# A change to a kernel

A Trainium2 kernel in Tile. Each change is traced through the code before it is run; then its result is given, and at the end why.

## The inputs

From the reference program:

~~~python
kernel_name = 'mk_decoder_preln_d1_seqx_r4_2af991'
~~~

The reference program's inputs, by name, type and shape:

~~~text
x: float32 [4, 512, 512]
ctx_2048: float32 [4, 64, 512]
L0_attn_Wq: float32 [2048, 512]
L0_attn_Wk: float32 [2048, 512]
L0_attn_Wv: float32 [2048, 512]
L0_attn_Wa: float32 [16, 512]
L0_attn_Wb: float32 [16, 512]
L0_attn_Wg: float32 [2048, 512]
L0_attn_Wo: float32 [512, 2048]
L0_attn_cw_q: float32 [2048, 4]
L0_attn_cb_q: float32 [2048]
L0_attn_cw_k: float32 [2048, 4]
L0_attn_cb_k: float32 [2048]
L0_attn_cw_v: float32 [2048, 4]
L0_attn_cb_v: float32 [2048]
L0_attn_A_log: float32 [16]
L0_attn_dt_bias: float32 [16]
L0_attn_norm_w: float32 [2048]
L0_xattn_Wq: float32 [512, 512]
L0_xattn_bq: float32 [512]
L0_xattn_Wkv: float32 [512, 1024]
L0_xattn_bkv: float32 [1024]
L0_xattn_Wp: float32 [512, 512]
L0_xattn_bp: float32 [512]
L0_ffn_ln1_w: float32 [512]
L0_ffn_ln2_w: float32 [512]
L0_ffn_wq: float32 [512, 2048]
L0_ffn_wk: float32 [512, 512]
L0_ffn_wv: float32 [512, 512]
L0_ffn_wo: float32 [2048, 512]
L0_ffn_qnorm_w: float32 [2048]
L0_ffn_knorm_w: float32 [512]
L0_ffn_router_w: float32 [512, 8]
L0_ffn_router_bias: float32 [8]
L0_ffn_wg: float32 [8, 512, 256]
L0_ffn_wu: float32 [8, 512, 256]
L0_ffn_wd: float32 [8, 256, 512]
~~~

## The kernel

This version passes the check below. Parts that the changes do not touch are left out, as marked.

~~~python
from contextlib import ExitStack
import numpy as np
import concourse.bass as bass
import concourse.tile as tile
from concourse import mybir
from concourse._compat import with_exitstack
F32 = mybir.dt.float32
AF = mybir.ActivationFunctionType
ALU = mybir.AluOpType
AX = mybir.AxisListType
PSUM = bass.MemoryType.PSUM
DRAM = bass.MemoryType.DRAM
P = 128
B, S, D = 4, 512, 512
NT = B * S // P
TB = S // P
KD = D // P
H1 = 16
HG = 2
NHG = H1 // HG
VD = H1 * P
M = 256
H2, HD2 = 16, 32
MAGIC = 1.5 * 2.0**23
H3, KV3, RD = 16, 4, 64
# ... lines 26 to 28 left out
C_ID, C_CAUSAL, C_ROPE, C_RANK, N_TAB = 0, 1, 2, 6, 7
def _tables():
    ta, t = np.zeros((P, N_TAB_A, P), np.float32), np.zeros((P, N_TAB, P), np.float32)
    r, c = np.arange(P)[:, None], np.arange(P)[None, :]
# ... lines 33 to 36 left out
    ta[:, C_INV : C_INV + 8] = np.eye(32, dtype=np.float32).reshape(1, 8, P)
    ta[:, C_ID4 : C_ID4 + 4] = (r == c)[:, None, :]
    t[:, C_CAUSAL] = np.where(c <= r, 0.0, MASKED)
    inv = (np.float32(1.0) / np.float32(1e6) ** (np.arange(0, RD, 2, dtype=np.float32) / np.float32(RD))).astype(np.float32)
    ang = (np.arange(S, dtype=np.float32)[:, None] * inv[None, :]).astype(np.float32)
    cos, sin = np.cos(ang), np.sin(ang)
    rope = np.concatenate([cos, cos, -sin, sin], axis=1).reshape(TB, P, P)
    t[:, C_ROPE : C_ROPE + TB] = rope.transpose(1, 0, 2)
    t[:, C_RANK, :NE] = np.arange(NE, 0, -1)
    return ta, t
def row(ap, shape):
    return ap.partition_broadcast(shape[0])
@with_exitstack
def decoder(ctx: ExitStack, tc: tile.TileContext, a: dict, out: bass.AP):
    nc = tc.nc
    x_t = a["x"].rearrange("(i p) d -> p i d", p=P)
    out_t = out.rearrange("(i p) d -> p i d", p=P)
    const = ctx.enter_context(tc.tile_pool(name="const", bufs=1))
    tab = const.tile([P, N_TAB, P], F32, name="tab")
    nc.sync.dma_start(tab, a["tables"])
    ident = tab[:, C_ID, :]
    mhalf = const.tile([P, 64], F32, name="mhalf")
    nc.vector.memset(mhalf, -0.5)
    def over(ap, n):
        return ap.unsqueeze(1).to_broadcast([P, n, ap.shape[1]])
    def along(ap, n):
        return ap.unsqueeze(2).to_broadcast([P, ap.shape[1], n])
    def rsqrt(dst, src, pool, add=0.0, mul=1.0):
        n = src.shape[1]
        t = pool.tile([P, 64], F32, name="rsq")
        nc.vector.tensor_scalar(t[:, :n], src, mul, add, ALU.mult, ALU.add)
        nc.gpsimd.tensor_tensor(dst, t[:, :n], mhalf[:, :n], ALU.pow)
    def layernorm(dst, src, pool):
        n = src.shape[1]
        mv = pool.tile([P, 4, 2], F32, name="ln_mv")
        for i in range(n):
            st = pool.tile([P, 6], F32, name="ln_st")
            nc.vector.bn_stats(st, src[:, i, :])
            nc.vector.bn_aggr(mv[:, i, :], st)
        rs = pool.tile([P, 4], F32, name="ln_rs")
# ... lines 77 to 82 stand in the diff
        keep = st.enter_context(tc.tile_pool(name="a_keep", bufs=1))
        wp = st.enter_context(tc.tile_pool(name="a_w", bufs=1))
        seq = st.enter_context(tc.tile_pool(name="a_seq", bufs=2))
        live = st.enter_context(tc.tile_pool(name="a_live", bufs=6))
        w2 = st.enter_context(tc.tile_pool(name="a_2", bufs=2))
        small = st.enter_context(tc.tile_pool(name="a_small", bufs=4))
        p_b = st.enter_context(tc.tile_pool(name="a_pb", bufs=4, space=PSUM))
        p_s = st.enter_context(tc.tile_pool(name="a_ps", bufs=2, space=PSUM))
        p_o = st.enter_context(tc.tile_pool(name="a_po", bufs=1, space=PSUM))
        tab_a = keep.tile([P, C_INV, P], F32, name="tab_a")
        nc.sync.dma_start(tab_a, a["a_tables"][:, 0:C_INV, :])
        up, ones1 = tab_a[:, C_UP, :], tab_a[:, C_ONE, 0:1]
        id4 = tab_a[:, C_ID4 : C_ID4 + 4, :].rearrange("p a b -> p (a b)")
        pp = keep.tile([P, 256], F32, name="pp")
        nc.sync.dma_start(pp, a["a_chan"])
        cw = pp[:, 0:192].rearrange("p (m h j) -> p m h j", m=3, h=H1)
        cb = pp[:, 192:240].rearrange("p (m h) -> p m h", m=3)
        nw = pp[:, 240:256]
        wab = keep.tile([P, KD, 32], F32, name="wab")
        nc.sync.dma_start(wab, a["a_wab"])
        dtb = keep.tile([P, H1], F32, name="dtb")
        nc.sync.dma_start(dtb, row(a["a_dt"], [P, H1]))
        alog = keep.tile([P, H1], F32, name="alog")
        nc.sync.dma_start(alog, row(a["a_alog"], [P, H1]))
        nc.scalar.activation(alog, alog, AF.Exp)
# ... lines 108 to 110 left out
        at_d = [dram.tile([HG * TB, CH], F32, name=f"at_d{n}") for n in range(SLOTS)]
        inv_d = [[dram.tile([HG * TB, CH], F32, name=f"{k}_d{n}") for k in "tx"] for n in range(2)]
        g_d = dram.tile([B, 2, H1 * TB, P], F32, name="g_d")
        r_d = [dram.tile([HG * TB, P], F32, name=f"r_d{n}") for n in range(SLOTS)]
        with tc.tile_pool(name="a_zero", bufs=1) as zp:
            zero = zp.tile([P, CH // P], F32, name="zero")
            nc.gpsimd.memset(zero, 0.0)
            for t in inv_d:
                for d in t:
                    nc.sync.dma_start(d.rearrange("c (p x) -> p c x", p=P), over(zero, HG * TB))
        elim = [keep.tile([2 * HG * TB * 4] + s, F32, name=n) for n, s in (("iA", [32, 32]), ("iT", [32, 32]), ("iW", [256]))]
        Yd = [keep.tile([P, TB, 64], F32, name=f"Y{n}") for n in range(2)]
# ... lines 123 to 131 left out
        def scale(dst, src, by, p):
            for c in range(TB):
                nc.scalar.activation(dst[:, c, :], src[:, c, :], AF.Identity, scale=by[:, p * TB + c : p * TB + c + 1])
        seqs = {}
        def prologue(b):
            x = []
            for c in range(TB):
                t = w2.tile([P, D], F32, name="x_in")
                nc.sync.dma_start(t, x_t[:, b * TB + c, :])
                x.append(t)
                if c % 2:
                    yield
                layernorm(t.unsqueeze(1), t.unsqueeze(1), small)
                if c == 0:
                    xnT = seq.tile([P, KD, S], F32, name="xnT")
                tp = p_b.tile([P, KD, P], F32, name="pb")
                for kd in range(KD):
                    nc.tensor.transpose(tp[:, kd, :], t[:, kd * P : (kd + 1) * P], ident)
                nc.scalar.copy(xnT[:, :, c * P : (c + 1) * P], tp)
                yield
            pab = p_b.tile([P, TB, 32], F32, name="pb")
            for c in range(TB):
                for kd in range(KD):
                    nc.tensor.matmul(pab[:, c, :], xnT[:, kd, c * P : (c + 1) * P], wab[:, kd, :], start=kd == 0, stop=kd == KD - 1)
            g_a, lg, beta, gam, ngam, gend, gall = (seq.tile([P, H1, TB], F32, name=n) for n in ("g_a", "lg", "beta", "gam", "ngam", "gend", "gall"))
            nc.scalar.activation(beta, pab[:, :, 16:32].rearrange("p i h -> p h i"), AF.Sigmoid)
            nc.vector.tensor_tensor(g_a, pab[:, :, 0:16].rearrange("p i h -> p h i"), along(dtb, TB), ALU.add)
# ... lines 159 to 178 left out
            pg = p_b.tile([P, 3, H1 * TB], F32, name="pb")
# ... lines 180 to 199 left out
            tp = p_b.tile([H1 * TB, 2, P], F32, name="pb")
# ... lines 201 to 217 left out
        def conv(b, hg, p, m, wt, dst):
            h = hg * HG + p
            xnT = seqs[b][0]
            pj = p_b.tile([P, S], F32, name="pb")
# ... lines 222 to 239 left out
        def stage1(m):
# ... lines 241 to 243 left out
            wk, wq = weights.pop((m, 1)), weights.pop((m, 0))
            def rows(n):
# ... lines 246 to 252 left out
            kT, kt = [], []
            ss = small.tile([P, HG * TB], F32, name="ss", bufs=2)
            for p in range(HG):
                t = live.tile([P, S], F32, name="kT")
# ... lines 257 to 261 left out
                tp = p_b.tile([P, TB, P], F32, name="pb")
# ... lines 263 to 286 left out
            for p in range(HG):
                scale(em[p], em[p], ee, p)
                pk = p_b.tile([P, TB, P], F32, name="pb")
# ... lines 290 to 292 left out
                at = w2.tile([P, TB, P], F32, name="at")
# ... lines 294 to 299 left out
            for p in range(HG):
# ... lines 301 to 309 left out
                pq = p_b.tile([P, TB, P], F32, name="pb")
# ... lines 311 to 318 left out
            pss = p_b.tile([P, HG * TB], F32, name="pb")
# ... lines 320 to 322 left out
            rq = small.tile([P, HG * TB], F32, name="rq", bufs=3)
# ... lines 324 to 369 left out
                x = w2.tile([P, TB, P], F32, name="X", bufs=4)
# ... lines 371 to 376 left out
        def stage2_values(m):
            b, hg = divmod(m, NHG)
            nr, rq = keys[m][4:]
            wv, wg = weights.pop((m, 2)), weights.pop((m, 3))
            tp = p_b.tile([HG * TB, P], F32, name="pb")
# ... lines 382 to 385 left out
            v_, gs = [], []
# ... lines 387 to 389 left out
                tp = p_b.tile([P, TB, P], F32, name="pb")
# ... lines 391 to 398 left out
                g = w2.tile([P, S], F32, name="gs", bufs=3)
# ... lines 400 to 408 left out
        def stage3(m):
            b, hg = divmod(m, NHG)
            xnT, beta, gam, ngam, gend, gall = seqs[b]
            kT, kd_, qg, pt, _, _ = keys.pop(m)
            Ts, Xs, ats = inverses.pop(m)
            v_, gs = pairs.pop(m)
            for p in range(HG):
                py = p_b.tile([P, TB, 64], F32, name="pb")
# ... lines 417 to 422 left out
                pt_ = p_b.tile([P, TB, 32], F32, name="pb")
                for c in range(TB):
                    nc.tensor.matmul(pt_[0:32, c, :], Xs[p][:, c, 32:64], Yd[p][:, c, 0:32], start=True, stop=True)
                px = p_b.tile([P, TB, 64], F32, name="pb")
# ... lines 427 to 434 left out
                py = p_b.tile([P, TB, 64], F32, name="pb")
# ... lines 436 to 442 left out
                px = p_b.tile([P, TB, 64], F32, name="pb")
# ... lines 444 to 454 left out
            po = [p_o.tile([P, TB, P], F32, name=f"po{p}") for p in range(HG)]
            for c in range(TB):
                cs = slice(c * P, (c + 1) * P)
                rs = []
                for p in range(HG):
# ... lines 460 to 463 left out
                    pk = p_s.tile([P, P], F32, name="ps")
                    nc.tensor.matmul(pk, kT[p][:, cs], st_[p], start=True, stop=True)
                    r = small.tile([P, P], F32, name="r", bufs=3)
                    nc.vector.scalar_tensor_tensor(r, pk, ngam[:, h, c : c + 1], v_[p][:, c, :], ALU.mult, ALU.add)
                    rs.append(r)
# ... lines 469 to 471 left out
                for p in range(HG):
                    pu = p_s.tile([P, P], F32, name="ps")
                    nc.tensor.matmul(pu, Xs[p][:, c, :], rs[p], start=True, stop=True)
                    u = small.tile([P, P], F32, name="u", bufs=4)
                    nc.scalar.copy(u, pu)
                    us.append(u)
                yield
                nst = list(st_)
                for p in range(HG):
                    h = hg * HG + p
                    if c < TB - 1:
                        pn = p_s.tile([P, P], F32, name="ps")
                        nc.tensor.matmul(pn, kd_[p][:, c, :], us[p], start=True, stop=True)
                        s_ = small.tile([P, P], F32, name="state", bufs=4)
                        if c == 0:
                            nc.scalar.copy(s_, pn)
# ... lines 488 to 490 left out
                for p in range(HG):
                    nc.tensor.matmul(po[p][:, c, :], us[p], pt[p][:, c, :], start=True, stop=c == 0)
                    if c > 0:
                        nc.tensor.matmul(po[p][:, c, :], st_[p], qg[p][:, cs], start=False, stop=True)
# ... lines 495 to 497 left out
            if hg == 0:
                acc[b] = w2.tile([P, S], F32, name="acc", bufs=1)
            for p in range(HG):
                o_ = w2.tile([P, S], F32, name="og", bufs=2)
                nc.vector.scalar_tensor_tensor(o_, chunks(po[p]), nw[:, hg * HG + p : hg * HG + p + 1], gs[p], ALU.mult, ALU.mult)
                og.append(o_)
            for p in range(HG):
                sq = w2.tile([P, S], F32, name="cv", bufs=5)
                nc.vector.tensor_tensor(sq, chunks(po[p]), rb[p], ALU.mult)
# ... lines 507 to 513 left out
        def output(m):
            b, hg = divmod(m, NHG)
            og = outs.pop(m)
            wot = wp.tile([P, HG, D], F32, name="wot", bufs=2)
            nc.sync.dma_start(wot, a["a_wo"][hg])
            for c in range(TB):
                pw = p_b.tile([P, D], F32, name="pb")
                for p in range(HG):
                    nc.tensor.matmul(pw, og[p][:, c * P : (c + 1) * P], wot[:, p, :], start=p == 0, stop=p == HG - 1)
                if hg == 0:
                    xa[c] = w2.tile([P, D], F32, name="xa", bufs=4)
                    nc.vector.tensor_copy(xa[c], pw)
                else:
                    nc.vector.tensor_tensor(xa[c], pw, xa[c], ALU.add)
                yield
            if hg == NHG - 1:
                pq = p_b.tile([P, TB], F32, name="pb")
                for c in range(TB):
                    nc.tensor.matmul(pq[:, c : c + 1], acc[b][:, c * P : (c + 1) * P], ones1, start=True, stop=True)
                rs = small.tile([P, TB], F32, name="a_rs")
                rsqrt(rs, pq, small, add=1e-6, mul=1.0 / VD)
                yield
                for c in range(TB):
                    xr = w2.tile([P, D], F32, name="x_in")
                    nc.sync.dma_start(xr, x_t[:, b * TB + c, :])
# ... lines 539 to 557 stand in the diff
        run(turns((stage2_inverse(0), 2), (stage1(1), 1)), stage2_values(0))
        for m in range(NP):
            rest = []
            if m:
                rest.append((output(m - 1), 1))
            if m + 2 < NP:
                if (m + 2) % NHG == 0:
                    assert (m + 2) // NHG in seqs
                rest.append((stage1(m + 2), 2))
            if m + 1 < NP:
                rest.append((stage2_values(m + 1), 1))
                rest.append((stage2_inverse(m + 1), 2))
            if (m + 4) % NHG == 0 and (m + 4) // NHG < B:
                rest.append((prologue((m + 4) // NHG), 1))
            rest = turns(*rest)
            for _ in stage3(m):
# ... lines 574 to 623 stand in the diff
            s = small.tile([P, H2], F32, name="fq_s")
            r = small.tile([P, H2], F32, name="fq_r")
            v = src.rearrange("p (n w) -> p n w", n=n)
            o = dst.rearrange("p (n w) -> p n w", n=n)
            nc.vector.tensor_reduce(s[:, :n], v, AX.X, ALU.max, apply_absolute_value=True)
            nc.vector.tensor_scalar(s[:, :n], s[:, :n], 1.0 / 127.0, 1e-8, ALU.mult, ALU.max)
            nc.vector.reciprocal(r[:, :n], s[:, :n])
            nc.vector.tensor_tensor(o, v, along(r[:, :n], width), ALU.mult)
            nc.vector.tensor_scalar(dst, dst, MAGIC, MAGIC, ALU.add, ALU.subtract)
            nc.vector.tensor_scalar(dst, dst, 127.0, -127.0, ALU.min, ALU.max)
            nc.gpsimd.tensor_tensor(o, o, along(s[:, :n], width), ALU.mult)
        ctxT = w1.tile([P, KD, M], F32, name="ctxT")
# ... lines 636 to 645 stand in the diff
            nc.vector.tensor_tensor(k, pk, bk, ALU.add)
# ... lines 647 to 655 stand in the diff
            nc.vector.tensor_scalar(v[:, :M], pv[:, :M], bv[:, c : c + 1], None, ALU.add)
            vq = w2.tile([P, D], F32, name="qq")
            quantised(vq[:, :M], v[:, :M], 1, M)
# ... lines 659 to 749 stand in the diff
            nc.scalar.activation(junk, src, AF.Square, accum_out=ss)
            r = small.tile([P, 1], F32, name="rms_r")
# ... lines 752 to 866 stand in the diff
        small = st.enter_context(tc.tile_pool(name="d_small", bufs=4))
        p_b = st.enter_context(tc.tile_pool(name="d_pb", bufs=2, space=PSUM))
        p_o = st.enter_context(tc.tile_pool(name="d_po", bufs=3, space=PSUM))
        ln2 = keep.tile([P, D], F32, name="ln2")
        nc.sync.dma_start(ln2, row(a["d_ln2"], [P, D]))
        rw = keep.tile([P, KD, NE], F32, name="rw")
        nc.sync.dma_start(rw, a["d_rw"].rearrange("(k p) e -> p k e", p=P))
        rb = keep.tile([P, NE], F32, name="rb")
        nc.sync.dma_start(rb, row(a["d_rb"], [P, NE]))
        def expert(e):
            wg = w2.tile([P, KD, NI], F32, name="wg")
            nc.sync.dma_start(wg, a["d_wg"][e].rearrange("(k p) c -> p k c", p=P))
            wu = w2.tile([P, KD, NI], F32, name="wu")
            nc.sync.dma_start(wu, a["d_wu"][e].rearrange("(k p) c -> p k c", p=P))
# ... lines 881 to 886 stand in the diff
        ss = keep.tile([P, NT], F32, name="ss")
        for i in range(NT):
            junk = w2.tile([P, D], F32, name="junk")
            nc.scalar.activation(junk, xs[:, i, :], AF.Square, accum_out=ss[:, i : i + 1])
        rr = keep.tile([P, NT], F32, name="rr")
        rsqrt(rr, ss, small, add=1e-6, mul=1.0 / D)
        for i in range(NT):
            h = w2.tile([P, D], F32, name="h")
            nc.vector.scalar_tensor_tensor(h, xs[:, i, :], rr[:, i : i + 1], ln2, ALU.mult, ALU.mult)
            tp = p_b.tile([P, KD, P], F32, name="pb")
            for kd in range(KD):
                nc.tensor.transpose(tp[:, kd, :], h[:, kd * P : (kd + 1) * P], ident)
            nc.scalar.copy(hT[:, :, i * P : (i + 1) * P], tp)
            for kd in range(KD):
                nc.tensor.matmul(plog[:, i, :], hT[:, kd, i * P : (i + 1) * P], rw[:, kd, :], start=kd == 0, stop=kd == KD - 1)
            x2 = w2.tile([P, D], F32, name="x2")
            nc.sync.dma_start(x2, x2d[i])
            nc.gpsimd.tensor_tensor(xs[:, i, :], xs[:, i, :], x2, ALU.add)
        sig = keep.tile([P, NT, NE], F32, name="sig")
        nc.scalar.activation(sig, plog, AF.Sigmoid)
        key = keep.tile([P, NT, NE], F32, name="key")
        nc.vector.tensor_tensor(key, sig, over(rb, NT), ALU.add)
        comb = keep.tile([P, NT, NE], F32, name="comb")
        hot = keep.tile([P, NT, NE], F32, name="hot")
        m = keep.tile([P, NT], F32, name="m")
        for n in range(2):
            nc.vector.tensor_reduce(m, key, AX.X, ALU.max)
            nc.vector.tensor_tensor(hot, key, along(m, NE), ALU.is_equal)
            nc.vector.tensor_tensor(hot, hot, over(tab[:, C_RANK, 0:NE], NT), ALU.mult)
            nc.vector.tensor_reduce(m, hot, AX.X, ALU.max)
            nc.vector.tensor_tensor(hot, hot, along(m, NE), ALU.is_equal)
# ... lines 918 to 923 left out
        nc.vector.tensor_reduce(m, comb, AX.X, ALU.add)
        nc.vector.reciprocal(m, m)
        nc.vector.tensor_tensor(comb, comb, along(m, NE), ALU.mult)
        for e in range(NE):
# ... lines 928 to 930 left out
            for b in range(B):
                act = w2.tile([P, NI // P, S], F32, name="act")
                for ic in range(NI // P):
                    pg, pu = (p_b.tile([P, S], F32, name=n) for n in ("pg", "pu"))
                    for w, pp_ in ((wg, pg), (wu, pu)):
                        for kd in range(KD):
                            nc.tensor.matmul(pp_, w[:, kd, ic * P : (ic + 1) * P], hT[:, kd, b * S : (b + 1) * S], start=kd == 0, stop=kd == KD - 1)
                    sg = w2.tile([P, S], F32, name="sg")
# ... lines 939 to 941 left out
                for c in range(TB):
                    i = b * TB + c
                    po = p_o.tile([P, D], F32, name="po", bufs=1)
                    for ic in range(NI // P):
                        nc.tensor.matmul(po, act[:, ic, c * P : (c + 1) * P], wd[:, ic, :], start=ic == 0, stop=ic == NI // P - 1)
                    nc.vector.scalar_tensor_tensor(xs[:, i, :], po, comb[:, i, e : e + 1], xs[:, i, :], ALU.mult, ALU.add)
                    if e == NE - 1:
                        nc.sync.dma_start(out_t[:, i, :], xs[:, i, :])
_OUT = (B, S, D)
def _layouts(i):
    def A(v):
        return np.ascontiguousarray(np.asarray(v))
    ta, t = _tables()
    d = {"tables": t, "a_tables": ta, "x": A(i["x"]).reshape(B * S, D)}
    w = np.stack([A(i[f"L0_attn_W{c}"]) for c in "qkvg"])
    d["a_w"] = A(w.reshape(4, NHG, HG * P, KD, P).transpose(1, 4, 0, 3, 2))
    d["a_wo"] = A(A(i["L0_attn_Wo"]).T.reshape(NHG, HG, P, D).transpose(0, 2, 1, 3))
    ab = np.concatenate([A(i["L0_attn_Wa"]), A(i["L0_attn_Wb"])])
    d["a_wab"] = A(ab.reshape(32, KD, P).transpose(2, 1, 0))
    cw = np.stack([A(i[f"L0_attn_cw_{c}"]) for c in "qkv"]).reshape(3, H1, P, 4)
# ... lines 962 to 970 left out
    d.update(b_wq=i["L0_xattn_Wq"], b_wkv=i["L0_xattn_Wkv"], b_wp=i["L0_xattn_Wp"], b_bq=i["L0_xattn_bq"], b_bp=i["L0_xattn_bp"])
    d.update(b_bk=bkv[:D], b_bv=bkv[D:].reshape(KD, P).T)
    f = {n: i[f"L0_ffn_{n}"] for n in ("wq", "wk", "wv", "wo", "qnorm_w", "knorm_w", "ln1_w", "ln2_w", "router_w", "router_bias", "wg", "wu", "wd")}
    d.update(c_wq=f["wq"], c_wk=f["wk"], c_wv=f["wv"], c_wo=f["wo"], c_qn=f["qnorm_w"], c_kn=f["knorm_w"], c_ln1=f["ln1_w"])
    d.update(d_ln2=f["ln2_w"], d_rw=f["router_w"], d_rb=f["router_bias"], d_wg=f["wg"], d_wu=f["wu"], d_wd=f["wd"])
# ... lines 976 to 993 left out
~~~

## The check

Each version is built for the chip and then run in the instruction-level simulator with its race detector on. The run must end, and the outputs must be finite and agree with the reference within bounds. A version can fail by a data race, a semaphore race, a deadlock, NaN or inf, wrong values, a read of memory that it has not written, or a refusal by the build. The simulator fills memory that was never written with NaN and refuses most reads of bytes that still belong to an earlier tile. Tile gives a tile its slot at its first write; tiles of one tag take their slots in the order in which the code first writes them, while other ready work may be reordered; a deadlock over slots is found when the kernel is built. The race detector takes semaphore waits and drains, with what follows from them, as order. Queue order serves between TensorE's matmuls and transposes, except in the row-tile case below; on another engine it does not order a compute instruction's write after an earlier compute instruction's read, whatever the distance. It also counts as data races, when nothing orders them, two engines on one PSUM bank and 32-partition quadrant, reads included; two matmuls from different row tiles of one tiling mode into one bank and quadrant; and two Pool instructions in which different Q7 cores both read or both write the same 16 partitions, the cores being counted from each operand's start partition. A wait on an engine's compute instruction covers its earlier compute instructions. Most reads of SBUF or PSUM bytes last written under another tensor's name are refused, padding included.

## Change 1, to the kernel above

~~~diff
--- before.py
+++ after.py
@@ -77,6 +77,19 @@
         rsqrt(rs[:, :n], mv[:, :n, 1], pool, add=1e-5)
         for i in range(n):
             nc.vector.tensor_scalar(dst[:, i, :], src[:, i, :], mv[:, i, 0:1], rs[:, i : i + 1], ALU.subtract, ALU.mult)
+    def run(*gs):
+        for g in gs:
+            for _ in g:
+                pass
+    def turns(*gs):
+        gs = [(g, n) for g, n in gs if g is not None]
+        while gs:
+            left = []
+            for g, n in gs:
+                if all(next(g, gs) is not gs for _ in range(n)):
+                    left.append((g, n))
+            gs = left
+            yield
     dram = ctx.enter_context(tc.tile_pool(name="dram", bufs=1, space=DRAM))
     x1d = dram.tile([NT, P, D], F32, name="x1d")
     with ExitStack() as st:
@@ -539,19 +552,6 @@
                     nc.vector.scalar_tensor_tensor(xr, xa[c], rs[:, c : c + 1], xr, ALU.mult, ALU.add)
                     nc.sync.dma_start(x1d[b * TB + c], xr)
                     yield
-        def run(*gs):
-            for g in gs:
-                for _ in g:
-                    pass
-        def turns(*gs):
-            gs = [(g, n) for g, n in gs if g is not None]
-            while gs:
-                left = []
-                for g, n in gs:
-                    if all(next(g, gs) is not gs for _ in range(n)):
-                        left.append((g, n))
-                gs = left
-                yield
         NP = B * NHG
         load_weights(0, 1, 0, 2, 3)
         run(prologue(0), stage1(0))
@@ -574,50 +574,39 @@
                 next(rest, None)
             run(rest)
         run(output(NP - 1))
-    stream = ctx.enter_context(tc.tile_pool(name="stream", bufs=1))
-    xs = stream.tile([P, NT, D], F32, name="xs")
-    for i in range(NT):
-        nc.sync.dma_start(xs[:, i, :], x1d[i])
-    cw_st = ctx.enter_context(ExitStack())
-    wc = cw_st.enter_context(tc.tile_pool(name="c_w", bufs=1))
-    c_wq = wc.tile([P, KD, H3 * P], F32, name="c_wq")
-    c_wk = wc.tile([P, KD, KV3 * P], F32, name="c_wk")
-    c_wv = wc.tile([P, KD, KV3 * P], F32, name="c_wv")
-    c_wo = wc.tile([P, H3, D], F32, name="c_wo")
     x2d = dram.tile([NT, P, D], F32, name="x2d")
+    x3d = dram.tile([NT, P, D], F32, name="x3d")
     with ExitStack() as st:
         keep = st.enter_context(tc.tile_pool(name="b_keep", bufs=1))
         small = st.enter_context(tc.tile_pool(name="b_small", bufs=4))
+        p_b = st.enter_context(tc.tile_pool(name="b_pb", bufs=3, space=PSUM))
+        p_s = st.enter_context(tc.tile_pool(name="b_ps", bufs=2, space=PSUM))
+        p_1 = st.enter_context(tc.tile_pool(name="b_p1", bufs=1, space=PSUM))
         prep = st.enter_context(ExitStack())
         w1 = prep.enter_context(tc.tile_pool(name="b_1", bufs=1))
         w2 = prep.enter_context(tc.tile_pool(name="b_prep", bufs=2))
-        p_s = st.enter_context(tc.tile_pool(name="b_ps", bufs=1, space=PSUM))
-        p_b = st.enter_context(tc.tile_pool(name="b_pb", bufs=2, space=PSUM))
-        p_o = st.enter_context(tc.tile_pool(name="b_po", bufs=1, space=PSUM))
-        p_a = st.enter_context(tc.tile_pool(name="b_pa", bufs=1, space=PSUM))
         wkv = w1.tile([P, KD, 2 * D], F32, name="wkv")
         ctx_s = w1.tile([P, 2, D], F32, name="ctx_s")
         nc.sync.dma_start(ctx_s, a["ctx"].rearrange("(k p) d -> p k d", p=P))
         nc.sync.dma_start(wkv, a["b_wkv"].rearrange("(k p) c -> p k c", p=P))
+        bk = w1.tile([P, D], F32, name="bk")
+        nc.sync.dma_start(bk, row(a["b_bk"], [P, D]))
+        bv = w1.tile([P, KD], F32, name="bv")
+        nc.sync.dma_start(bv, a["b_bv"])
         wq = keep.tile([P, KD, D], F32, name="wq")
         nc.sync.dma_start(wq, a["b_wq"].rearrange("(k p) c -> p k c", p=P))
         wpj = keep.tile([P, KD, D], F32, name="wpj")
         nc.sync.dma_start(wpj, a["b_wp"].rearrange("(k p) c -> p k c", p=P))
-        bq = keep.tile([P, D], F32, name="bq")
-        nc.sync.dma_start(bq, row(a["b_bq"], [P, D]))
-        bk = keep.tile([P, D], F32, name="bk")
-        nc.sync.dma_start(bk, row(a["b_bk"], [P, D]))
-        bp = keep.tile([P, D], F32, name="bp")
-        nc.sync.dma_start(bp, row(a["b_bp"], [P, D]))
-        bv = keep.tile([P, KD], F32, name="bv")
-        nc.sync.dma_start(bv, a["b_bv"])
-        for t, n in ((c_wq, "c_wq"), (c_wk, "c_wk"), (c_wv, "c_wv"), (c_wo, "c_wo")):
-            nc.sync.dma_start(t, a[n].rearrange("(k p) c -> p k c", p=P))
-        def transposed(src, pool, name):
+        rows = {}
+        for n, src, w in (("bq", "b_bq", D), ("bp", "b_bp", D), ("ln1", "c_ln1", D), ("qw", "c_qn", H3 * P), ("kw", "c_kn", KV3 * P)):
+            rows[n] = keep.tile([P, w], F32, name=n)
+            nc.sync.dma_start(rows[n], row(a[src], [P, w]))
+        bq, bp, ln1, qw, kw = rows.values()
+        def transposed(src, pool, name, bufs=2):
             tp = p_b.tile([P, KD, P], F32, name="pb")
             for kd in range(KD):
                 nc.tensor.transpose(tp[:, kd, :], src[:, kd * P : (kd + 1) * P], ident)
-            t = pool.tile([P, KD, P], F32, name=name)
+            t = pool.tile([P, KD, P], F32, name=name, bufs=bufs)
             nc.scalar.copy(t, tp)
             return t
         def quantised(dst, src, n, width):
@@ -636,10 +625,10 @@
         for kt in range(2):
             t = transposed(ctx_s[:, kt, :], w2, "xT")
             nc.vector.tensor_copy(ctxT[:, :, kt * P : (kt + 1) * P], t)
-        kT = keep.tile([P, KD, M], F32, name="kT")
-        val = keep.tile([P, 2, D], F32, name="val")
+        x_kT = keep.tile([P, KD, M], F32, name="x_kT")
+        x_val = keep.tile([P, 2, D], F32, name="x_val")
         for kt in range(2):
-            pk = p_o.tile([P, D], F32, name="po")
+            pk = p_b.tile([P, D], F32, name="pb")
             for kd in range(KD):
                 nc.tensor.matmul(pk, ctxT[:, kd, kt * P : (kt + 1) * P], wkv[:, kd, 0:D], start=kd == 0, stop=kd == KD - 1)
             k = w2.tile([P, D], F32, name="xn")
@@ -647,9 +636,9 @@
             kq = w2.tile([P, D], F32, name="qq")
             quantised(kq, k, H2, HD2)
             t = transposed(kq, w2, "xT")
-            nc.vector.tensor_copy(kT[:, :, kt * P : (kt + 1) * P], t)
+            nc.vector.tensor_copy(x_kT[:, :, kt * P : (kt + 1) * P], t)
         for c in range(KD):
-            pv = p_o.tile([P, D], F32, name="po")
+            pv = p_b.tile([P, D], F32, name="pb")
             for kd in range(KD):
                 nc.tensor.matmul(pv[:, :M], wkv[:, kd, D + c * P : D + (c + 1) * P], ctxT[:, kd, :], start=kd == 0, stop=kd == KD - 1)
             v = w2.tile([P, D], F32, name="xn")
@@ -659,91 +648,11 @@
             tp = p_b.tile([P, KD, P], F32, name="pb")
             for kt in range(2):
                 nc.tensor.transpose(tp[:, kt, :], vq[:, kt * P : (kt + 1) * P], ident)
-            nc.scalar.copy(val[:, :, c * P : (c + 1) * P], tp[:, 0:2, :])
+            nc.scalar.copy(x_val[:, :, c * P : (c + 1) * P], tp[:, 0:2, :])
         prep.close()
         w2 = st.enter_context(tc.tile_pool(name="b_2", bufs=2))
-        def queries(i):
-            xn = w2.tile([P, D], F32, name="xn")
-            layernorm(xn.unsqueeze(1), xs[:, i : i + 1, :], small)
-            xT = transposed(xn, w2, "xT")
-            pq = p_o.tile([P, D], F32, name="po")
-            for kd in range(KD):
-                nc.tensor.matmul(pq, xT[:, kd, :], wq[:, kd, :], start=kd == 0, stop=kd == KD - 1)
-            q = w2.tile([P, D], F32, name="q")
-            nc.vector.tensor_tensor(q, pq, bq, ALU.add)
-            nc.scalar.mul(q, q, float(1.0 / np.sqrt(np.float32(HD2))))
-            qq = w2.tile([P, D], F32, name="qq")
-            quantised(qq, q, H2, HD2)
-            return transposed(qq, w2, "qT")
-        def probabilities(qT, cc, ssum):
-            ps = p_s.tile([P, 4, 2, M], F32, name="ps")
-            for c in range(2):
-                for j in range(4):
-                    r = slice(j * HD2, (j + 1) * HD2)
-                    nc.tensor.matmul(ps[:, j, c, :], qT[r, 2 * cc + c, :], kT[r, 2 * cc + c, :], start=True, stop=True)
-            nm = small.tile([P, 8], F32, name="nm")
-            nc.vector.tensor_reduce(nm, ps.rearrange("p j c m -> p (j c) m"), AX.X, ALU.max, negate=True)
-            e = w2.tile([P, 8, M], F32, name="e")
-            for n in range(8):
-                h = (2 * cc + n % 2) * 4 + n // 2
-                nc.scalar.activation(e[:, n, :], ps[:, n // 2, n % 2, :], AF.Exp, bias=nm[:, n : n + 1], accum_out=ssum[:, h : h + 1])
-            ef = e.rearrange("p n m -> p (n m)")
-            nc.gpsimd.tensor_scalar(ef, ef, 255.0, MAGIC, ALU.mult, ALU.add)
-            return e
-        def weighted(e, cc, pa):
-            for m in range(4):
-                tp = p_b.tile([P, 4, P], F32, name="pb")
-                for n in range(2):
-                    for kt in range(2):
-                        nc.tensor.transpose(tp[:, 2 * n + kt, :], e[:, 2 * m + n, kt * P : (kt + 1) * P], ident)
-                eT = w2.tile([P, 4, P], F32, name="eT", bufs=3)
-                nc.vector.tensor_scalar(eT, tp, MAGIC, None, ALU.subtract)
-                for n in range(2):
-                    h = (2 * cc + n) * 4 + m
-                    for kt in range(2):
-                        nc.tensor.matmul(pa[:, h * HD2 : (h + 1) * HD2], eT[:, 2 * n + kt, :], val[:, kt, h * HD2 : (h + 1) * HD2], start=kt == 0, stop=kt == 1)
-        qT = queries(0)
-        ssum = small.tile([P, H2], F32, name="ssum")
-        e = probabilities(qT, 0, ssum)
-        for i in range(NT):
-            pa = p_a.tile([P, D], F32, name="pa")
-            e1 = probabilities(qT, 1, ssum)
-            if i + 1 < NT:
-                qT = queries(i + 1)
-            weighted(e, 0, pa)
-            if i + 1 < NT:
-                ssum_next = small.tile([P, H2], F32, name="ssum")
-                e = probabilities(qT, 0, ssum_next)
-            weighted(e1, 1, pa)
-            nc.vector.tensor_scalar(ssum, ssum, 255.0, None, ALU.mult)
-            nc.vector.reciprocal(ssum, ssum)
-            at = w2.tile([P, D], F32, name="q")
-            nc.vector.tensor_tensor(at.rearrange("p (h d) -> p h d", h=H2), pa.rearrange("p (h d) -> p h d", h=H2), along(ssum, HD2), ALU.mult)
-            aT = transposed(at, w2, "xT")
-            pw = p_o.tile([P, D], F32, name="po")
-            for kd in range(KD):
-                nc.tensor.matmul(pw, aT[:, kd, :], wpj[:, kd, :], start=kd == 0, stop=kd == KD - 1)
-            x2 = w2.tile([P, D], F32, name="x2")
-            nc.vector.tensor_tensor(x2, pw, bp, ALU.add)
-            nc.gpsimd.tensor_tensor(x2, x2, xs[:, i, :], ALU.add)
-            nc.sync.dma_start(x2d[i], x2)
-            layernorm(xs[:, i : i + 1, :], x2.unsqueeze(1), small)
-            if i + 1 < NT:
-                ssum = ssum_next
-    with ExitStack() as st:
-        keep = st.enter_context(tc.tile_pool(name="c_keep", bufs=1))
-        w2 = st.enter_context(tc.tile_pool(name="c_2", bufs=2))
-        small = st.enter_context(tc.tile_pool(name="c_small", bufs=4))
-        p_s = st.enter_context(tc.tile_pool(name="c_ps", bufs=2, space=PSUM))
-        p_b = st.enter_context(tc.tile_pool(name="c_pb", bufs=2, space=PSUM))
-        p_o = st.enter_context(tc.tile_pool(name="c_po", bufs=2, space=PSUM))
-        ln1 = keep.tile([P, D], F32, name="ln1")
-        nc.sync.dma_start(ln1, row(a["c_ln1"], [P, D]))
-        qw = keep.tile([P, H3 * P], F32, name="qw")
-        nc.sync.dma_start(qw, row(a["c_qn"], [P, H3 * P]))
-        kw = keep.tile([P, KV3 * P], F32, name="kw")
-        nc.sync.dma_start(kw, row(a["c_kn"], [P, KV3 * P]))
-        SC = float(1.0 / np.sqrt(P))
+        wc = st.enter_context(tc.tile_pool(name="c_w", bufs=3))
+        SC2 = 1.0 / P
         def rms(src, n):
             ss = small.tile([P, 1], F32, name="rms_s")
             junk = w2.tile([P, D], F32, name="junk", bufs=1)
@@ -752,115 +661,233 @@
             rsqrt(r, ss, small, add=1e-6, mul=1.0 / n)
             return r
         def rope(t, n, c):
-            v = t.rearrange("p (h d) -> p h d", h=n)
+            u = t.rearrange("p (h d) -> p h d", h=n)
             ang = tab[:, C_ROPE + c, :]
-            t1 = w2.tile([P, 8, RD], F32, name="rope_c", bufs=1)
-            t2 = w2.tile([P, 8, RD], F32, name="rope_s", bufs=1)
+            t1 = w2.tile([P, 4, RD], F32, name="rope_c")
+            t2 = w2.tile([P, 4, RD], F32, name="rope_s")
             hd = RD // 2
-            for h0 in range(0, n, 8):
-                m = min(8, n - h0)
-                u = v[:, h0 : h0 + m, :]
-                nc.gpsimd.tensor_tensor(t2[:, :m, 0:hd], u[:, :, hd:RD], over(ang[:, RD : RD + hd], m), ALU.mult)
-                nc.gpsimd.tensor_tensor(t2[:, :m, hd:RD], u[:, :, 0:hd], over(ang[:, RD + hd : 2 * RD], m), ALU.mult)
-                nc.vector.tensor_tensor(t1[:, :m, :], u[:, :, 0:RD], over(ang[:, 0:RD], m), ALU.mult)
-                nc.vector.tensor_tensor(u[:, :, 0:RD], t1[:, :m, :], t2[:, :m, :], ALU.add)
-        kv = {}
+            nc.gpsimd.tensor_tensor(t2[:, :n, 0:hd], u[:, :, hd:RD], over(ang[:, RD : RD + hd], n), ALU.mult)
+            nc.gpsimd.tensor_tensor(t2[:, :n, hd:RD], u[:, :, 0:hd], over(ang[:, RD + hd : 2 * RD], n), ALU.mult)
+            nc.vector.tensor_tensor(t1[:, :n, :], u[:, :, 0:RD], over(ang[:, 0:RD], n), ALU.mult)
+            nc.vector.tensor_tensor(u[:, :, 0:RD], t1[:, :n, :], t2[:, :n, :], ALU.add)
+        hTs = {}
+        def cross(i):
+            xi = w2.tile([P, D], F32, name="xi")
+            nc.sync.dma_start(xi, x1d[i])
+            yield
+            xn = w2.tile([P, D], F32, name="xn", bufs=1)
+            layernorm(xn.unsqueeze(1), xi.unsqueeze(1), small)
+            yield
+            xT = transposed(xn, w2, "xT")
+            yield
+            pq = p_b.tile([P, D], F32, name="pb")
+            for kd in range(KD):
+                nc.tensor.matmul(pq, xT[:, kd, :], wq[:, kd, :], start=kd == 0, stop=kd == KD - 1)
+            q = w2.tile([P, D], F32, name="xq", bufs=1)
+            nc.vector.tensor_tensor(q, pq, bq, ALU.add)
+            yield
+            nc.scalar.mul(q, q, float(1.0 / np.sqrt(np.float32(HD2))))
+            qq = w2.tile([P, D], F32, name="qq", bufs=1)
+            quantised(qq, q, H2, HD2)
+            yield
+            yield
+            qT = transposed(qq, w2, "x_qT")
+            yield
+            ssum = small.tile([P, H2], F32, name="ssum", bufs=2)
+            pa = p_1.tile([P, D], F32, name="pa")
+            def weighted(e, hs):
+                tp = p_b.tile([P, 4, P], F32, name="pb")
+                for n in range(2):
+                    for kt in range(2):
+                        nc.tensor.transpose(tp[:, 2 * n + kt, :], e[:, n, kt * P : (kt + 1) * P], ident)
+                eT = w2.tile([P, 4, P], F32, name="x_eT")
+                nc.vector.tensor_scalar(eT, tp, MAGIC, None, ALU.subtract)
+                yield
+                for n, h in enumerate(hs):
+                    for kt in range(2):
+                        nc.tensor.matmul(pa[:, h * HD2 : (h + 1) * HD2], eT[:, 2 * n + kt, :], x_val[:, kt, h * HD2 : (h + 1) * HD2], start=kt == 0, stop=kt == 1)
+            before = None
+            for n in range(0, H2, 2):
+                hs = (n // 8 * 8 + n // 2 % 4, n // 8 * 8 + n // 2 % 4 + 4)
+                ps = p_1.tile([P, 2, M], F32, name="x_ps")
+                for m, h in enumerate(hs):
+                    r = slice(h % 4 * HD2, (h % 4 + 1) * HD2)
+                    nc.tensor.matmul(ps[:, m, :], qT[r, h // 4, :], x_kT[r, h // 4, :], start=True, stop=True)
+                nm = small.tile([P, 2], F32, name="nm")
+                nc.vector.tensor_reduce(nm, ps, AX.X, ALU.max, negate=True)
+                e = w2.tile([P, 2, M], F32, name="x_e", bufs=3)
+                for m, h in enumerate(hs):
+                    nc.scalar.activation(e[:, m, :], ps[:, m, :], AF.Exp, bias=nm[:, m : m + 1], accum_out=ssum[:, h : h + 1])
+                ef = e.rearrange("p n m -> p (n m)")
+                nc.gpsimd.tensor_scalar(ef, ef, 255.0, MAGIC, ALU.mult, ALU.add)
+                yield
+                if before:
+                    yield from weighted(*before)
+                before = (e, hs)
+            nc.vector.tensor_scalar(ssum, ssum, 255.0, None, ALU.mult)
+            nc.vector.reciprocal(ssum, ssum)
+            yield
+            yield from weighted(*before)
+            at = w2.tile([P, D], F32, name="xn", bufs=1)
+            nc.vector.tensor_tensor(at.rearrange("p (h d) -> p h d", h=H2), pa.rearrange("p (h d) -> p h d", h=H2), along(ssum, HD2), ALU.mult)
+            yield
+            aT = transposed(at, w2, "xT")
+            yield
+            pw = p_b.tile([P, D], F32, name="pb")
+            for kd in range(KD):
+                nc.tensor.matmul(pw, aT[:, kd, :], wpj[:, kd, :], start=kd == 0, stop=kd == KD - 1)
+            x2 = w2.tile([P, D], F32, name="x2")
+            nc.vector.tensor_tensor(x2, pw, bp, ALU.add)
+            nc.gpsimd.tensor_tensor(x2, x2, xi, ALU.add)
+            nc.sync.dma_start(x2d[i], x2)
+            yield
+            x3 = w2.tile([P, D], F32, name="x3")
+            layernorm(x3.unsqueeze(1), x2.unsqueeze(1), small)
+            nc.sync.dma_start(x3d[i], x3)
+            yield
+            r = rms(x3, D)
+            h = w2.tile([P, D], F32, name="xn", bufs=1)
+            nc.vector.scalar_tensor_tensor(h, x3, r, ln1, ALU.mult, ALU.mult)
+            yield
+            hTs[i] = transposed(h, w2, "hT", bufs=3)
+            yield
+        kv, qs = {}, {}
+        chunk_q = [(a["c_wk"], 0), (a["c_wv"], 0)] + [(a["c_wq"], g * D) for g in range(4)]
+        ahead_q, ahead_o = [], []
+        def load_q(n):
+            w, c0 = chunk_q[n % len(chunk_q)]
+            t = wc.tile([P, KD, D], F32, name="c_q")
+            nc.sync.dma_start(t, w[:, c0 : c0 + D].rearrange("(k p) c -> p k c", p=P))
+            ahead_q.append(t)
+        def load_o(n):
+            t = wc.tile([P, 4, D], F32, name="c_o", bufs=2)
+            nc.sync.dma_start(t, a["c_wo"][n % 4 * D : (n % 4 + 1) * D].rearrange("(k p) c -> p k c", p=P))
+            ahead_o.append(t)
         def qkv(i):
             c = i % TB
+            hT = hTs.pop(i)
+            def project(n):
+                w = ahead_q.pop(0)
+                pj = p_b.tile([P, D], F32, name="pb")
+                for kd in range(KD):
+                    nc.tensor.matmul(pj, hT[:, kd, :], w[:, kd, :], start=kd == 0, stop=kd == KD - 1)
+                if 6 * i + n + 3 < 6 * NT:
+                    load_q(6 * i + n + 3)
+                return pj
+            def channels(t, dst):
+                tp = p_b.tile([P, 4, P], F32, name="pb")
+                for n in range(4):
+                    nc.tensor.transpose(tp[:, n, :], t[:, n * P : (n + 1) * P], ident)
+                nc.scalar.copy(dst, tp)
             kT, val = (w2.tile([P, KV3, P], F32, name=n, bufs=TB + 1) for n in ("kT", "val"))
             kv[i] = (kT, val)
-            r = rms(xs[:, i, :], D)
-            h = w2.tile([P, D], F32, name="h", bufs=1)
-            nc.vector.scalar_tensor_tensor(h, xs[:, i, :], r, ln1, ALU.mult, ALU.mult)
-            tp = p_b.tile([P, KD, P], F32, name="pb")
-            for kd in range(KD):
-                nc.tensor.transpose(tp[:, kd, :], h[:, kd * P : (kd + 1) * P], ident)
-            hT = w2.tile([P, KD, P], F32, name="hT", bufs=1)
-            nc.scalar.copy(hT, tp)
-            def project(w, c0):
-                pj = p_o.tile([P, D], F32, name="po")
-                for kd in range(KD):
-                    nc.tensor.matmul(pj, hT[:, kd, :], w[:, kd, c0 : c0 + D], start=kd == 0, stop=kd == KD - 1)
-                return pj
-            pk = project(c_wk, 0)
+            pk = project(0)
             rk = rms(pk, KV3 * P)
             kk = w2.tile([P, KV3 * P], F32, name="kk", bufs=1)
             nc.vector.scalar_tensor_tensor(kk, pk, rk, kw, ALU.mult, ALU.mult)
+            yield
             rope(kk, KV3, c)
-            pv = project(c_wv, 0)
+            pv = project(1)
             nc.scalar.copy(val.rearrange("p g d -> p (g d)"), pv)
-            q = w2.tile([P, H3 * P], F32, name="q", bufs=1)
+            yield
+            channels(kk, kT)
             sq = small.tile([P, 4], F32, name="sq")
+            before = None
+            qT = []
             for g in range(4):
-                pq = project(c_wq, g * D)
+                pq = project(2 + g)
                 junk = w2.tile([P, D], F32, name="junk", bufs=1)
                 nc.scalar.activation(junk, pq, AF.Square, accum_out=sq[:, g : g + 1])
-                nc.vector.tensor_copy(q[:, g * D : (g + 1) * D], pq)
+                q = w2.tile([P, D], F32, name="q")
+                nc.vector.tensor_tensor(q, pq, qw[:, g * D : (g + 1) * D], ALU.mult)
+                rope(q, 4, c)
+                yield
+                if before is not None:
+                    qT.append(w2.tile([P, 4, P], F32, name="qT", bufs=7))
+                    channels(before, qT[-1])
+                    yield
+                before = q
             rq = small.tile([P, 1], F32, name="rq")
             nc.vector.tensor_reduce(rq, sq, AX.X, ALU.add)
-            rsqrt(rq, rq, small, add=1e-6, mul=1.0 / (H3 * P))
-            nc.vector.scalar_tensor_tensor(q, q, rq, qw, ALU.mult, ALU.mult)
-            rope(q, H3, c)
-            tp = p_b.tile([P, KV3, P], F32, name="pb")
-            for g in range(KV3):
-                nc.tensor.transpose(tp[:, g, :], kk[:, g * P : (g + 1) * P], ident)
-            nc.scalar.copy(kT, tp)
-            qT = w2.tile([P, H3, P], F32, name="qT")
-            for g in range(4):
-                tp = p_b.tile([P, 4, P], F32, name="pb")
-                for n in range(4):
-                    nc.tensor.transpose(tp[:, n, :], q[:, (4 * g + n) * P : (4 * g + n + 1) * P], ident)
-                nc.scalar.copy(qT[:, 4 * g : 4 * g + 4, :], tp)
-            return qT
-        qT = qkv(0)
-        for i in range(NT):
+            rsqrt(rq, rq, small, add=1e-6 / SC2, mul=1.0 / (H3 * P) / SC2)
+            yield
+            qT.append(w2.tile([P, 4, P], F32, name="qT", bufs=7))
+            channels(before, qT[-1])
+            qs[i] = (qT, rq)
+        def attention(i):
             c = i % TB
             tiles = [kv[k] for k in range(i - c, i + 1)]
             nk = (c + 1) * P
-            nextq = None
+            qT, rq = qs.pop(i)
             oT = w2.tile([P, H3, P], F32, name="oT", bufs=1)
-            def scores(hp):
-                ps = p_s.tile([P, 2, S], F32, name="ps")
-                for n in range(2):
-                    for k, (kT, _) in enumerate(tiles):
-                        nc.tensor.matmul(ps[:, n, k * P : (k + 1) * P], qT[:, 2 * hp + n, :], kT[:, hp // 2, :], start=True, stop=True)
-                diag = ps[:, :, nk - P : nk]
-                nc.vector.tensor_tensor(diag, diag, over(tab[:, C_CAUSAL, :], 2), ALU.add)
-                nm = small.tile([P, 2], F32, name="nm")
-                nc.vector.tensor_reduce(nm, ps[:, :, :nk], AX.X, ALU.max, negate=True)
-                nc.vector.tensor_scalar(nm, nm, SC, None, ALU.mult)
-                e = w2.tile([P, 2, S], F32, name="e")
-                es = small.tile([P, 2], F32, name="es")
-                for n in range(2):
-                    nc.scalar.activation(e[:, n, :nk], ps[:, n, :nk], AF.Exp, bias=nm[:, n : n + 1], scale=SC, accum_out=es[:, n : n + 1])
+            both = 2 if c < 2 else 1
+            def scores(g, out):
+                e = w2.tile([P, 4, S], F32, name="e")
+                es = small.tile([P, 4], F32, name="es")
+                nm = small.tile([P, 4], F32, name="nm")
+                for n in range(0, 4, both):
+                    ps = p_s.tile([P, both, S // both], F32, name="ps")
+                    for m in range(both):
+                        for k, (kT, _) in enumerate(tiles):
+                            nc.tensor.matmul(ps[:, m, k * P : (k + 1) * P], qT[g][:, n + m, :], kT[:, g, :], start=True, stop=True)
+                    diag = ps[:, :, nk - P : nk]
+                    nc.vector.tensor_tensor(diag, diag, over(tab[:, C_CAUSAL, :], both), ALU.add)
+                    nc.vector.tensor_reduce(nm[:, n : n + both], ps[:, :, :nk], AX.X, ALU.max, negate=True)
+                    nc.vector.tensor_scalar(nm[:, n : n + both], nm[:, n : n + both], rq, None, ALU.mult)
+                    for m in range(both):
+                        nc.scalar.activation(e[:, n + m, :nk], ps[:, m, :nk], AF.Exp, bias=nm[:, n + m : n + m + 1], scale=rq, accum_out=es[:, n + m : n + m + 1])
+                    yield
                 nc.vector.reciprocal(es, es)
-                for n in range(2):
+                for n in range(4):
                     nc.vector.tensor_scalar(e[:, n, :nk], e[:, n, :nk], es[:, n : n + 1], None, ALU.mult)
-                return e
-            e = scores(0)
-            for hp in range(H3 // 2):
-                e_next = scores(hp + 1) if hp + 1 < H3 // 2 else None
-                po = p_o.tile([P, 2, P], F32, name="po")
-                for k0 in range(0, c + 1, 2):
-                    m = min(2, c + 1 - k0)
-                    tp = p_b.tile([P, 2, 2, P], F32, name="pb")
-                    for k in range(m):
-                        for n in range(2):
-                            nc.tensor.transpose(tp[:, k, n, :], e[:, n, (k0 + k) * P : (k0 + k + 1) * P], ident)
-                    eT = w2.tile([P, 2, 2, P], F32, name="eT")
-                    nc.scalar.copy(eT[:, :m], tp[:, :m])
-                    for k in range(m):
-                        nc.tensor.matmul(po, tiles[k0 + k][1][:, hp // 2, :], eT[:, k], start=k0 + k == 0, stop=k0 + k == c)
-                nc.vector.tensor_copy(oT[:, 2 * hp : 2 * hp + 2, :], po)
-                e = e_next
-                if hp == 4 and i + 1 < NT:
-                    nextq = qkv(i + 1)
-            pw = p_o.tile([P, D], F32, name="po")
-            for h in range(H3):
-                nc.tensor.matmul(pw, oT[:, h, :], c_wo[:, h, :], start=h == 0, stop=h == H3 - 1)
-            nc.vector.tensor_tensor(xs[:, i, :], pw, xs[:, i, :], ALU.add)
-            qT = nextq
-    cw_st.close()
+                out.append(e)
+                yield
+            def values(g, e):
+                po = p_1.tile([P, 4, P], F32, name="po")
+                for k, (_, val) in enumerate(tiles):
+                    tp = p_b.tile([P, 4, P], F32, name="pb")
+                    for n in range(4):
+                        nc.tensor.transpose(tp[:, n, :], e[:, n, k * P : (k + 1) * P], ident)
+                    eT = w2.tile([P, 4, P], F32, name="eT")
+                    nc.scalar.copy(eT, tp)
+                    yield
+                    nc.tensor.matmul(po, val[:, g, :], eT, start=k == 0, stop=k == c)
+                nc.vector.tensor_copy(oT[:, 4 * g : 4 * g + 4, :], po)
+                yield
+            es = []
+            yield from scores(0, es)
+            for g in range(4):
+                if g < 3:
+                    yield from scores(g + 1, es)
+                yield from values(g, es.pop(0))
+            x3 = w2.tile([P, D], F32, name="x3_in")
+            nc.sync.dma_start(x3, x3d[i])
+            pw = p_1.tile([P, D], F32, name="po")
+            for n in range(4):
+                w = ahead_o.pop(0)
+                for m in range(4):
+                    nc.tensor.matmul(pw, oT[:, 4 * n + m, :], w[:, m, :], start=n + m == 0, stop=n + m == 6)
+                if 4 * i + n + 2 < 4 * NT:
+                    load_o(4 * i + n + 2)
+                yield
+            nc.vector.tensor_tensor(x3, pw, x3, ALU.add)
+            nc.sync.dma_start(x3d[i], x3)
+        for n in range(3):
+            load_q(n)
+        for n in range(2):
+            load_o(n)
+        run(cross(0))
+        run(turns((cross(1), 2), (qkv(0), 1)))
+        for i in range(NT):
+            rest = []
+            if i + 1 < NT:
+                rest.append((qkv(i + 1), 1))
+            if i + 2 < NT:
+                rest.append((cross(i + 2), 2))
+            rest = turns(*rest)
+            for _ in attention(i):
+                next(rest, None)
+            run(rest)
     with ExitStack() as st:
         keep = st.enter_context(tc.tile_pool(name="d_keep", bufs=1))
         w2 = st.enter_context(tc.tile_pool(name="d_2", bufs=2))
@@ -881,6 +908,9 @@
             wd = w2.tile([P, NI // P, D], F32, name="wd")
             nc.sync.dma_start(wd, a["d_wd"][e].rearrange("(k p) c -> p k c", p=P))
             return wg, wu, wd
+        xs = keep.tile([P, NT, D], F32, name="xs")
+        for i in range(NT):
+            nc.sync.dma_start(xs[:, i, :], x3d[i])
         weights = expert(0)
         hT = keep.tile([P, KD, NT * P], F32, name="hT")
         plog = p_o.tile([P, NT, NE], F32, name="plog", bufs=1)
~~~

### Trace

1. The hunks, in order.
- Hunks 1 and 2 move `run` and `turns` from phase A to the top level of `decoder`; no tiles.
- Hunk 3 drops `xs`, its loads and the resident `c_w*` tiles, adds DRAM `x3d`, and sets the PSUM pools to `b_pb` (3), `b_ps` (2), `b_p1` (1). `bk` and `bv` move to `w1`; `ln1`, `qw`, `kw` move to `b_keep`; `transposed` takes `bufs`.
- Hunks 4 and 5 rename `kT`, `val` to `x_kT`, `x_val`; `pk` and `pv` take tag `pb`.
- Hunk 6 removes `queries`, `probabilities`, `weighted`, the phase C pools and the phase boundary; it opens `c_w` (3) and sets `SC2`.
- Hunk 7 adds the generators `cross`, `qkv`, `attention`, streamed weights `c_q` and `c_o`, a one-bank `x_ps`, a folded softmax scale and `stop=n + m == 6`.
- Hunk 8 loads `xs` from `x3d` in phase D.

2. PSUM banks. Each `pb` is 2 KiB: 3 banks. `ps` is `[P, both, S // both]`, 512 fp32, 2 banks. `p_1` has the tags `pa`, `x_ps` (`[P, 2, M]`, 512 fp32) and `po`, one bank each. The sum is 3 + 2 + 3 = 8, exactly what exists.

3. Do the score matmuls put two row tiles in one bank? They read 32 partitions, `r = slice(h % 4 * HD2, ...)`. For n = 0, 2, 4, 6, `hs` is (0,4), (1,5), (2,6), (3,7); for n = 8 it is (8,12), for n = 14 (11,15). All 16 heads appear once, and both heads of a pair share `h % 4`, so one tile gets one row tile. The next trip uses another row tile in the same bank, since `x_ps` has one slot. The Trainium skill, PSUM — Partial Sum Buffer, says different row tiles in one bank need software synchronisation. The new tile is first written after the release of the old one, which follows the reduce and the `Exp` reads, and those waited on the old matmuls. That is a semaphore chain.

4. Pool lifetimes. `w1` and the prep pool now open after the PSUM pools and close at `prep.close()`, before `b_2` and `c_w` open, so the order is last in, first out. `bk` and `bv` are read only in the preparation lines printed before that close. `rows.values()` unpacks in insertion order, matching `bq, bp, ln1, qw, kw`.

5. SBUF per partition in the merged phase, in KiB. `const` 3.75. `b_keep`: `wq` 8, `wpj` 8, rows 2+2+2+8+2, `x_kT` 4, `x_val` 4, total 40. `c_w`: `c_q` 24, `c_o` 16. `b_2`: xi 4, xn 2, xT 4, xq 2, qq 2, x_qT 4, x_eT 4, x_e 6, x2 4, x3 4, hT 6, junk 2, rope 4, kT 10, val 10, kk 2, q 4, qT 14, oT 8, e 16, eT 4, x3_in 4, total 120. `small` is about 2.5: `rsq` 1, `fq_s` and `fq_r` 0.5, the rest smaller. The sum is about 206.3, close to the limit. In bytes: 3840 + 40960 + 40960 + 122880 = 208640; `small` at 32 bytes minimum: rsq 1024, fq 512, ssum 128, ten small tags at 128 (ln_mv, ln_st, ln_rs, nm, rms_s, rms_r, sq, rq, es, one spare) 1280, total 2944. That gives 211584 against about 212992 from the Trainium skill, SBUF — State Buffer. It fits by about 1.4 KiB. Lines 108 to 110 are left out and are not counted.

6. Can the slots deadlock? Yield counts: `qkv` has 2 + (1+2+2+2) + 1 = 10; `attention` has 3×4 + 2×4 + 4 = 24 at c = 0, and 5×4 + 5×4 + 4 = 44 at c = 3; `cross` has about 30, taken two a turn.
- `qT` (7): `attention(i)` holds 4. `qkv(i+1)` writes at turns 5, 7, 9 (seven tiles) and the eighth at turn 11, which needs `qT[0]` of tile i. `scores(0)` ends by yield 5, so that slot's readers come earlier.
- `kT`, `val` (5): at c = 3 four are held and `qkv(i+1)` takes the fifth. At i = 4 the tile for 5 reuses the slot of tile 0, finished.
- `c_q` (3): `load_q(6 * i + n + 3)` is traced after the matmuls that read the popped tile. `c_o` (2) has the same pattern.
- `pb` (3): `pk`, `pv`, `pq`, `pw` and every `tp` are read before the next `yield`, so none is held across generators.
- `nm` (4, shared): a `scores` tile lives at most 4 yields, that is 8 steps of `cross`, which allocates one `nm` every two steps. At c ≥ 2 the attention tile is written in trip 1 and last read in trip 4, with three yields between: 6 steps, 3 allocations. One plus three is 4, which fits.
- `xn` (1): `xn`, `at`, `h` each are transposed before the next is written, and only one `cross` is open. `po` (1): the copy to `oT` precedes `pw`.

7. Who writes the new names before the first read? `hTs[i]` comes from `cross(i)`, completed by `run(rest)` one round before `qkv(i)`. `x3d[i]` is stored in `cross(i)`, loaded in `attention(i)`, stored again after the add, and loaded in phase D; all go through the one DRAM pool tile, whose accesses Tile orders. `e` is written and read only over `:nk`; `k` runs to c, so the transposes end at `nk`. At c = 1, `ps[:, m, 128:256]` ends at the 256 columns available.

8. Weight order. Chunk `(6i + n) % 6` gives wk, wv, then wq groups 0 to 3, matching `project(0)`, `project(1)`, `project(2 + g)`. `load_o` takes rows `n % 4 * 512` onward, heads 4n to 4n+3, matching `oT[:, 4 * n + m, :]`.

9. The folded scale. `rsqrt` gives (sq/2048/SC2 + 1e-6/SC2)^-0.5 = sqrt(SC2) × the old `rq` = `SC` × `rq`. Rotation is linear, and the score partitions are query tokens, so the per-token `scale=rq` is equivalent. The mask is now scaled by `rq` too; `MASKED` is in left-out lines. Group g uses kv head g, as `hp // 2` did. `rq` has 4 slots with two live.

10. The flag `stop=n + m == 6`: does it end the group early or twice? With n and m in 0 to 3, the sum 6 occurs only at (3,3), and the sum 0 only at (0,0). So 16 matmuls form one group. Other generators' matmuls between the yields go to other banks, which leaves its written-bits alone.

11. `pa` groups. Each head's `start=kt == 0` clears the bank's bits, but the group finishes at kt = 1 before the next begins, and data stay. All 512 columns are written before `at` reads them. `ssum` is scaled after all 16 `accum_out` writes.

12. Engines. The Pool instructions of hunk 7 (`ef`, `t2`, `x2` with `xi`) use SBUF only, from partition 0. Each VectorE instruction has at most one PSUM tensor input. ScalarE and VectorE both read `pq` and `ps`; Tile serialises two engines on one bank of a tile.

13. No fault was found. The riskiest new access is the reuse of the `x_ps` bank by another row tile, closed by `ps = p_1.tile([P, 2, M], F32, name="x_ps")` inside the loop, with its release wait. The remaining exposure is the narrow SBUF margin. The forecast is a pass.

Verdict before the run: it passes the check (chance of passing: 66 in 100).

### Result

The version passed the check. It also gave the right result on a Trainium2 chip.

## Why change 1 passed

A near version failed with a data race:

~~~text
PsumBankConflict: PSUM bank conflict (core 0): PE WRITE(x_ps_17722) and the earlier PE WRITE(x_ps_17722) both use PSUM bank 6, partitions 0-31, and nothing orders them: the earlier instruction is PE instruction #5185 and engine PE is only synchronized with PE instructions through #5184. PSUM collision: two Tensor Engine matmuls from different row tiles (stationary operands at SBUF partitions 0 and 32, tiling mode 32x128) write the same PSUM bank quadrant (partitions 0-127 and 0-127) without ordering. The PE array runs different row tiles of one tiling mode concurrently; on trn2 this is NRT error 1004 (PSUM_COLLISION) at 4 or more fp32 columns per matmul and silently wrong sums at 1-2 columns [cut]
~~~

From that version to this one:

~~~diff
--- before.py
+++ after.py
@@ -709,5 +709,5 @@
             before = None
             for n in range(0, H2, 2):
-                hs = (n, n + 1)
+                hs = (n // 8 * 8 + n // 2 % 4, n // 8 * 8 + n // 2 % 4 + 4)
                 ps = p_1.tile([P, 2, M], F32, name="x_ps")
                 for m, h in enumerate(hs):
~~~

The weakest place is the new score tile in `cross`: `ps = p_1.tile([P, 2, M], F32, name="x_ps")` is 512 fp32, one bank, written by two matmuls whose stationary operand is `qT[r, h // 4, :]` with `r = slice(h % 4 * HD2, (h % 4 + 1) * HD2)`.

The deciding rule is in the message and in the Trainium skill, PSUM — Partial Sum Buffer: different row tiles of one tiling mode must not write one bank quadrant unsynchronised, and queue order does not serve between them.

In the near version `hs = (n, n + 1)` gives heads 0 and 1 on the first trip, so `r` starts at partitions 0 and 32, the two row tiles that the message names. The message gives PE #5185 and the later write the same tile name, `x_ps_17722`, so they are the two matmuls of one trip.

The passing line pairs heads h and h + 4: (0,4) to (3,7), then (8,12) to (11,15). Both share `h % 4`, so each tile sees one row tile. Between trips the row tile changes, but the new tile waits for the release of the old one, after its reduce and `Exp` reads. The earlier kernel avoided the conflict with `ps[:, j, c, :]`, one bank per row tile `j`.

The trace in hindsight. The forecast was right. Step 3 decided it: it enumerated `hs` and found one row tile per `x_ps`. The pairing, more than the reuse ranked first in step 13, is what the near version broke.

Step 5: "`small` is about 2.5"; its own byte sum gives 2944 bytes, about 2.9 KiB. Step 6 says `cross` "allocates one `nm` every two steps"; its first two trips allocate on consecutive steps, since `before` is still `None` on the first. The count of 3 allocations during the life of an attention tile still holds, because those two trips allocate after the attention yields 4 and 5, outside that span.

Step 5 padded `small` with a guessed spare tag and an approximate limit; step 9 left `MASKED` to unprinted lines. The build and both runs settle the SBUF margin, the slot deadlock doubt and the scaled mask for these inputs.

To carry over. When matmuls with 32-partition stationary operands of one tiling mode are regrouped into a one-bank PSUM tile, list the start partition of each: writes into one quadrant of that tile that nothing orders must come from one row tile, and a change of row tile there needs another bank or quadrant, or a wait or an explicit drain between.
